# A change to a kernel

A Trainium2 kernel in raw Bass. Each change is traced through the code before it is run; then its result is given, and at the end why.

## The inputs

The reference program's inputs, by name, type and shape:

~~~text
L0_attn_x: float32 [8, 512, 128]
L0_attn_W_q: float32 [128, 128]
L0_attn_b_q: float32 [128]
L0_attn_W_k: float32 [128, 128]
L0_attn_b_k: float32 [128]
L0_attn_W_v: float32 [128, 128]
L0_attn_b_v: float32 [128]
L0_attn_W_o: float32 [128, 128]
L0_attn_b_o: float32 [128]
L0_attn_rel_k_table: float32 [5, 8]
L0_attn_rel_v_table: float32 [5, 8]
L0_ffn_Wqkv: float32 [6, 128, 3072]
L0_ffn_q_scale: float32 [6, 64]
L0_ffn_k_scale: float32 [6, 64]
L0_ffn_Wo: float32 [6, 1024, 128]
L0_ffn_ln_g: float32 [6, 128]
L0_ffn_ln_b: float32 [6, 128]
L0_ffn_W1: float32 [6, 128, 682]
L0_ffn_b1: float32 [6, 682]
L0_ffn_W2: float32 [6, 341, 128]
L0_ffn_b2: float32 [6, 128]
~~~

## The kernel

This version passes the check below. Parts that the changes do not touch are left out, as marked.

~~~python
from contextlib import ExitStack
import numpy as np
import concourse.bass as bass
from concourse import mybir
from concourse.alu_op_type import AluOpType as ALU
F32 = mybir.dt.float32
F32R = mybir.dt.float32r
BF16 = mybir.dt.bfloat16
I32 = mybir.dt.int32
ACT = mybir.ActivationFunctionType
X = mybir.AxisListType.X
P = 128
B, N, D = 8, 512, 128
TPS = N // P
H = 16
HA = D // H
HB = 64
INNER = H * HB
W = 32
NW = P // W
PAIRS = H // 2
# ... lines 22 to 25 left out
SCALE_A = float(np.float32(1.0) / np.sqrt(np.float32(HA)))
RSQRT_SEED = float(0x5F3759DF)
HB1 = HB + 1
C_ID = 0
# ... lines 30 to 34 left out
C_PART = C_NEAR + H
# ... lines 36 to 57 left out
    first = (np.arange(P)[:, None] < W) & (k2 < W)
# ... lines 59 to 62 left out
    copy = np.arange(P) // HA % 4
# ... lines 64 to 70 left out
def rsqrt_steps(dve, sem, count, y, x, half_x, tmp):
    def step(instruction):
        nonlocal count
        count = count + 1
        instruction.then_inc(sem, 1)
    step(dve.tensor_scalar(y.bitcast(I32), x.bitcast(I32), 1, None, ALU.arith_shift_right))
    dve.wait_ge(sem, count)
    step(dve.tensor_scalar(y.bitcast(I32), y.bitcast(I32), -1.0, RSQRT_SEED, ALU.mult, ALU.add))
    step(dve.tensor_scalar(half_x, x, -0.5, None, ALU.mult))
    for _ in range(3):
        dve.wait_ge(sem, count)
        step(dve.tensor_tensor(tmp, y, y, ALU.mult))
        dve.wait_ge(sem, count)
        step(dve.tensor_tensor(tmp, tmp, half_x, ALU.mult))
# ... lines 85 to 91 stand in the diff
        NT = B * TPS
        stats = sb("n_stats", [P, NT, 6])
        mv = sb("n_mv", [P, NT, 2])
        var = sb("n_var", [P, NT])
# ... lines 96 to 110 stand in the diff
            pool.wait_ge(const_in, 16)
            pool.tensor_copy(rank["id_bf"][:], rank["const"][:, C_ID:C_ID + P]).then_inc(const_made, 1)
            pool.tensor_copy(rank["mask_bf"][:], rank["const"][:, C_MQ:C_NEAR]).then_inc(const_made, 1)
# ... lines 114 to 121 stand in the diff
                    dve.wait_ge(stats_made, NT)
                dve.bn_aggr(mv[:, i, :], stats[:, i, :]).then_inc(mv_made, 1)
            dve.wait_ge(mv_made, NT)
            dve.tensor_scalar(var[:], mv[:, :, 1], eps, None, ALU.add).then_inc(chain, 1)
            dve.wait_ge(chain, 1)
            rsqrt_steps(dve, chain, 1, rstd[:], var[:], half_x[:], tmp[:])
            dve.wait_ge(chain, 1 + RSQRT_OPS)
            for i in range(NT):
# ... lines 130 to 136 stand in the diff
        G = 4
        NG = H // G
        w_pad = sb("a_w_pad", [P, 2, H, 4, HA])
        b_pad = sb("a_b_pad", [P, 2, NG])
        b_low = sb("a_b_low", [P, 2, NG])
# ... lines 142 to 144 left out
        bias = sb("a_bias", [P, 4, D])
        rel = sb("a_rel", [P, 2, 3, HA])
        kv_bias = sb("a_kv_bias", [P, 2, 3, D])
# ... lines 148 to 150 left out
        qkT = sb("a_qkT", [P, 2, NG, N], F32R)
        high = sb("a_high", [P, 2, N], F32R)
        lowT = sb("a_lowT", [P, 2, N])
        va = sb("a_va", [P, TPS, H, 32])
        sumsT = sb("a_sumsT", [P, NG, P])
        near = sb("a_near", [P, 5, TPS, D])
# ... lines 157 to 172 left out
        S = ctx.enter_context(nc.psum_tensor("a_S", [P, 4, 512], F32))
        PT = ctx.enter_context(nc.psum_tensor("a_PT", [P, 2, 512], F32))
        O = ctx.enter_context(nc.psum_tensor("a_O", [P, NG, P], F32))
        M = ctx.enter_context(nc.psum_tensor("a_M", [P, 512], F32))
        SUMS, TURNED, Y = slice(0, 9 * H), slice(160, 160 + P), slice(288, 288 + D)
        ident = rank["const"][:, C_ID:C_ID + P]
        part = rank["const"][:, C_PART:C_PART + 4]
# ... lines 180 to 188 left out
        split_ready = sem("a_split_ready")
        qkT_ready = sem("a_qkT_ready")
        near_mm = sem("a_near_mm")
        near_ready = sem("a_near_ready")
# ... lines 193 to 203 left out
        d01_ready, p01_ready = sem("a_d01_ready"), sem("a_p01_ready")
# ... lines 205 to 216 stand in the diff
                for g in range(G):
                    rows = slice(32 * g + HA * r, 32 * g + HA * (r + 1))
                    for i, b in enumerate((bq, bk)):
                        sp.dma_start(b_pad[rows, i, :], b.rearrange("(n g d) -> g d n", g=G, d=HA)[g],
                                     allow_slow_non_contiguous=True).then_inc(par_in, 16)
                    sp.dma_start(r_pad[rows, :], rel_k[0:1, :].rearrange("a d -> d a"),
                                 allow_slow_non_contiguous=True).then_inc(par_in, 16)
            for i, w in enumerate((Wq, Wk, Wv)):
                sp.dma_start(w_all[:, D * i:D * (i + 1)], w).then_inc(par_in, 16)
            sp.dma_start(wo[:], Wo).then_inc(par_in, 16)
            for i, b in enumerate((bq, bk, bv, bo)):
# ... lines 228 to 233 stand in the diff
                sp.dma_start(xo[:], x[bass.ds(s, 1), :, :].rearrange("a (t p) d -> p (a t) d", p=P)).then_inc(xo_in, 16)
            load_xa(0)
            load_xo(0)
            with sp.Fori(1, B) as s:
                sp.wait_ge(turned, s)
                load_xa(s)
                sp.wait_ge(seq_done, s * TPS + 1)
                load_xo(s)
        PAR = 16 * (4 * (2 + 3 * G) + 3 + 1 + 4 + 2)
        @block.gpsimd
        def _(pool):
            pool.memset(xT[:, 0:1], 0.0).then_inc(zeroed, 1)
            pool.memset(va[:, :, :, HA:HA + 1], 1.0).then_inc(zeroed, 1)
            pool.memset(va[:, :, :, HA + 1:], 0.0).then_inc(zeroed, 1)
            pool.wait_ge(par_in, PAR)
            for i in range(2):
                for r in range(3):
                    pool.tensor_tensor(kv_bias[:, i, r, :].rearrange("p (h d) -> p h d", h=H),
                                       bias[:, 1 + i, :].rearrange("p (h d) -> p h d", h=H),
                                       bc(rel[:, i, r, :], 1, H), ALU.add).then_inc(bias_made, 1)
            pool.tensor_tensor(b_pad[:, 1, :], b_pad[:, 1, :], r_pad[:].broadcast_to([P, NG]), ALU.add).then_inc(bias_made, 1)
            pool.wait_ge(bias_made, 7)
            pool.tensor_tensor(b_low[:], b_pad[:], bc(part[:, 0:2], 2, NG), ALU.mult).then_inc(bias_made, 1)
            with pool.Fori(0, B) as s:
                pool.wait_ge(xo_in, 16 * s + 16)
                pool.tensor_tensor(xo[:], xo[:], bc(bias[:, 3, :], 1, TPS), ALU.add).then_inc(bias_made, 1)
                pool.wait_ge(near_ready, 6 * TPS * (s + 1))
                for i in range(2):
                    pool.tensor_tensor(prod[:, i, :, :], near[:, 0, :, :], near[:, 1 + i, :, :], ALU.mult).then_inc(prods, 1)
                for qt in range(TPS):
                    u = s * TPS + qt
                    pool.wait_ge(p01_ready, u + 1)
                    for i in range(2):
                        pool.tensor_tensor(pv_near[:, i, :].rearrange("p (h d) -> p h d", h=H),
                                           near[:, 3 + i, qt, :].rearrange("p (h d) -> p h d", h=H),
                                           bc(p01[:, i, :], 2, HA), ALU.mult).then_inc(pool_chain, 1)
                    pool.tensor_tensor(p_sum[:], p01[:, 0, :], p01[:, 1, :], ALU.add).then_inc(pool_chain, 1)
                    pool.wait_ge(pool_chain, 4 * u + 2)
                    pool.tensor_tensor(pv_near[:, 0, :], pv_near[:, 0, :], pv_near[:, 1, :], ALU.add).then_inc(pool_chain, 1)
        @block.tensor
        def _(pe):
            def near_products(s, qt):
                if qt >= 2:
                    pe.wait_ge(near_ready, 6 * (s * TPS + qt - 1))
                pe.matmul(S[:, 2 + qt % 2, 0:3 * D], xT[:, 1 + P * qt:1 + P * (qt + 1)], w_all[:], start=True, stop=True)
                pe.matmul(PT[:, qt % 2, 0:2 * D], xT[:, P * qt:P * (qt + 1)], w_all[:, D:3 * D],
                          start=True, stop=True).then_inc(near_mm, 1)
# ... lines 281 to 319 left out
            def turn_sums(s, qt):
# ... lines 321 to 324 left out
                for g in range(NG):
                    last = pe.matmul(M[:, 36 * g:36 * (g + 1)], sumsT[:, g, :], keep, start=True, stop=True,
                                     skip_group_check=True)
# ... lines 328 to 336 left out
            with pe.Fori(0, B) as s:
                pe.wait_ge(xa_in, 16 * s + 16)
                for t in range(TPS):
# ... lines 340 to 350 stand in the diff
                                  xT[:, 1:N + 1], start=True, stop=True).then_inc(proj, 1)
                pe.wait_ge(qkT_ready, 2 * NG * s + 2 * NG)
                pe.wait_ge(near_ready, 6 * TPS * (s + 1))
# ... lines 354 to 425 left out
        def _(dve):
# ... lines 427 to 436 left out
            def normalize(s, qt):
# ... lines 438 to 447 left out
                dve.tensor_tensor(on[:].rearrange("p (h d) -> p h d", h=H),
                                  num[:].rearrange("p (h d) -> p h d", h=H), bc(rden[:], 2, HA),
                                  ALU.mult).then_inc(fin, 1)
            def add_output(s, qt):
                dve.wait_ge(y_mm, s * TPS + qt + 1)
                if qt == 0:
# ... lines 454 to 478 stand in the diff
                                      X, ALU.add).then_inc(s01_ready, 1)
                dve.wait_ge(s01_ready, 2 * s + 2)
                dve.tensor_tensor(s01[:, 1, 0, :], s01[:, 1, 0, :], near_mask, ALU.add).then_inc(sm_ready, 1)
# ... lines 482 to 508 left out
def windowed_layers(nc, Wqkv, qs, ks, Wout, ln_g, ln_b, W1, b1, W2, b2, state, total, rank, out):
    with ExitStack() as ctx:
        sb = lambda n, s, d=F32: ctx.enter_context(nc.sbuf_tensor(n, s, d))
        sem = lambda n: ctx.enter_context(nc.semaphore(n))
# ... lines 513 to 520 left out
        gbc = sb("gbc", [P, 2])
# ... lines 522 to 534 left out
        va = sb("va", [P, 2, 2, PAIRS, HB1])
# ... lines 536 to 547 left out
        xf = sb("xf", [P, 2, TPS, D])
        fsf = sb("fsf", [P, 2, N + 1])
        cen, sqf = t2[:, 0, :].rearrange("p (a n) -> p a n", a=2), t2[:, 1, :].rearrange("p (a n) -> p a n", a=2)
        var, rstd = sb("f_var", [P, 2 * TPS]), sb("f_rstd", [P, 2 * TPS])
        half_v, f_tmp = sb("f_half", [P, 2 * TPS]), sb("f_tmp", [P, 2 * TPS])
        fh, fl = sb("fh", [P, 2, N], F32R), sb("fl", [P, 2, N], F32R)
        gel = sq[:, 0, :].rearrange("p (a n) -> p a n", a=2)
        xr = sq[:, 1, :].rearrange("p (a t d) -> p a t d", a=2, t=TPS)
        PS = ctx.enter_context(nc.psum_tensor("PS", [P, 8, 512], F32))
        ident = rank["const"][:, C_ID:C_ID + P]
        id_bf, mask_bf, mean_w = rank["id_bf"], rank["mask_bf"], rank["mean_w"]
        mask_q = {t: mask_bf[:, 2 * W * (t == 0):2 * W * (t == 0) + 2 * W] for t in range(TPS)}
        RN_OPS = RSQRT_OPS + 1
        FFW_IN = 16 * (1 + 3 * 3 + 2 + 1)
# ... lines 562 to 565 left out
        raw_in, wout_in, scale_in, ffw_in = sem("raw_in"), sem("wout_in"), sem("scale_in"), sem("ffw_in")
        x_in = [sem(f"x_in{t}") for t in range(TPS)]
        vs_in = [sem("vs_in0"), sem("vs_in1")]
        xf_in = [sem("xf_in0"), sem("xf_in1")]
        xr_in = [sem("xr_in0"), sem("xr_in1")]
        out_done = sem("out_done")
        hi_made, lo_made, rope_made = sem("hi_made"), sem("lo_made"), sem("rope_made")
# ... lines 573 to 576 left out
        q_mm, k_mm, v_mm = sem("q_mm"), sem("k_mm"), sem("v_mm")
# ... lines 578 to 592 left out
        xf_begun = sem("xf_begun")
# ... lines 594 to 600 left out
        attn_done = sem("attn_done")
        ft_mm, fsf_made, mean_mm, cen_made = sem("ft_mm"), sem("fsf_made"), sem("mean_mm"), sem("cen_made")
        sqf_made, var_mm, f_chain, rb_mm = sem("sqf_made"), sem("var_mm"), sem("f_chain"), sem("rb_mm")
        xn_made, fh_made, fl_made, b2_made = sem("xn_made"), sem("fh_made"), sem("fl_made"), sem("b2_made")
# ... lines 605 to 607 left out
        ffn_done = sem("ffn_done")
        totaled = sem("totaled")
        block = ctx.enter_context(nc.Block())
# ... lines 611 to 618 left out
        def number(lay, s, t):
# ... lines 620 to 627 stand in the diff
        @block.sync
        def _(sp):
            def load_attention(lay):
                sp.dma_start(w_raw, Wqkv[bass.ds(lay, 1), :, :].rearrange("a c n -> (a c) n")).then_inc(raw_in, 16)
                sp.dma_start(w_out[:], Wout[bass.ds(lay, 1), :, :].rearrange("a (j p) d -> p (a j) d", p=P)).then_inc(wout_in, 16)
# ... lines 633 to 638 left out
            def load_ffn(lay):
                sp.dma_start(w1_raw[:], W1[bass.ds(lay, 1), :, :].rearrange("a c n -> (a c) n")).then_inc(ffw_in, 16)
                for j, (o, w) in enumerate(FC):
                    sp.dma_start(w2[0:w, j, :], W2[bass.ds(lay, 1), o:o + w, :].rearrange("a c n -> (a c) n")).then_inc(ffw_in, 16)
                    for i in range(2):
                        sp.dma_start(b1c[0:w, i, j:j + 1],
                                     b1[bass.ds(lay, 1), FF * i + o:FF * i + o + w].rearrange("a c -> c a"),
                                     allow_slow_non_contiguous=True).then_inc(ffw_in, 16)
                for i, v in enumerate((ln_g, ln_b)):
                    sp.dma_start(gbc[:, i:i + 1], v[bass.ds(lay, 1), :].rearrange("a c -> c a"),
                                 allow_slow_non_contiguous=True).then_inc(ffw_in, 16)
                sp.dma_start(b2r[:], b2[bass.ds(lay, 1), :].broadcast_to([P, D])).then_inc(ffw_in, 16)
# ... lines 651 to 656 stand in the diff
                    if 0 in ages:
                        if t == 0:
                            sp.wait_ge(ffn_done, lay * B + s + 1)
                        sp.wait_ge(attn_done, T + 1)
                        src = state[:, bass.ds(s, 1), t, :].rearrange("p a d -> p (a d)")
                        sp.dma_start(xcur[:, t, :], src).then_inc(x_in[t], 16)
                    if 1 in ages:
                        sp.wait_ge(v_made, 2 * T)
                        sp.wait_ge(pv_mm, T)
                        now, last = tm % 2, 1 - tm % 2
                        for par in range(2):
                            r = 2 * W * par
                            for to, tile, at, n in [(r, last, P - W, W)] + [(r + W, now, 0, W)]:
                                sp.dma_start(vs[to:to + n, now, 0, :, :], va[at:at + n, tile, par, :, :]).then_inc(vs_in[now], 16)
                            for w in range(1, NW):
                                k = placed(par, w)
                                if k is not None:
# ... lines 674 to 689 stand in the diff
                    for a in range(2):
# ... lines 691 to 697 stand in the diff
                layer(lay, True)
# ... lines 699 to 704 left out
        def _(pool):
# ... lines 706 to 710 left out
            def layer(lay):
# ... lines 712 to 735 left out
                def norm(i):
                    for a in range(2):
                        pool.wait_ge(cen_made, lay * B + i * 2 + a + 1)
                        pool.tensor_tensor(sqf[:, a, :], cen[:, a, :], cen[:, a, :], ALU.mult).then_inc(sqf_made, 1)
                def step(old, new):
                    if new is not None:
                        norm(new)
                    pool.wait_ge(ffw_in, FFW_IN * lay + FFW_IN)
# ... lines 744 to 750 stand in the diff
        def _(pe):
            def split_matmul(out, hi, lo, w_hi, w_lo):
# ... lines 753 to 759 stand in the diff
                last.then_inc(done, 1)
            def turn_tile(i, bank, t, done):
                for j in range(PAIRS):
                    last = pe.transpose(PS[:, bank + j // 4, P * (j % 4):P * (j % 4 + 1)],
                                        t1[:, t % 2, i, P * j:P * (j + 1)], ident)
                last.then_inc(done, 1)
            def score_pairs(t, pairs):
                for pair in pairs:
                    for w in range(NW):
                        last = pe.matmul(PS[W * w:W * (w + 1), 6 + pair // 4, P * (pair % 4):P * (pair % 4 + 1)],
# ... lines 770 to 773 left out
            def slot(lay, s, t, ages):
                T = number(lay, s, t)
                (s1, tile1), (s2, tile2) = before(s, t, 1), before(s, t, 2)
                if 0 in ages:
# ... lines 778 to 780 left out
                    pe.transpose(PS[:, 3, 0:P], xcur[:, t, :], ident).then_inc(xt_mm, 1)
                if 3 in ages:
                    pe.wait_ge(oT_made, 2 * T)
                    for pair in range(PAIRS):
# ... lines 785 to 794 stand in the diff
                    pe.wait_ge(qn_made, T)
                    turn_tile(0, 4, tile1, qt_mm)
                    if 2 in ages:
                        pe.wait_ge(e_made, 2 * (T - 1))
                    pe.wait_ge(kn_made, T)
                    turn_tile(1, 6, tile1, kt_mm)
# ... lines 801 to 807 stand in the diff
                    for c in range(2):
                        pe.wait_ge(pw_made, 2 * (T - 2) + c + 1)
                        for j in range(4):
# ... lines 811 to 816 stand in the diff
                    pe.wait_ge(carried, T)
                    for par in range(2):
                        pe.matmul(PS[:, 6 + par, :], id_bf[:], bc(mask_q[tile1], 1, PAIRS),
                                  start=True, stop=False, skip_group_check=True)
                    score_pairs(tile1, range(0, 2))
                if 2 in ages:
# ... lines 823 to 825 left out
                    for c, done in enumerate((pv_half, pv_mm)):
# ... lines 827 to 829 left out
                        for pair in range(4 * c, 4 * (c + 1)):
                            for par in range(2):
                                rows = slice(2 * W * par, 2 * W * (par + 1))
                                for w in range(NW):
                                    k = placed(par, w)
                                    v = va[rows, tile2 % 2, par, pair, :] if k is None else vs[rows, tile2 % 2, k, pair, :]
                                    last = pe.matmul(PS[W * w:W * (w + 1), 2 * c + par, HB1 * (pair % 4):HB1 * (pair % 4 + 1)],
# ... lines 837 to 842 stand in the diff
                    if 0 in ages:
                        pe.wait_ge(v_made, 2 * T + 2)
                    pe.wait_ge(on_made, 2 * T)
                    for c in range(2):
                        for j in range(4):
                            last = pe.transpose(PS[:, 4 + c, P * j:P * (j + 1)],
                                                on[:, 4 * c + j, :, :].rearrange("p r d -> p (r d)"), ident)
# ... lines 850 to 877 stand in the diff
                    if j == 0:
                        pe.wait_ge(fl_made, U + 1)
                    for k, (sem_read, done) in enumerate(((gel_made, g_mm), (h_made, a_mm))):
                        bank = 2 + (6 * a + 2 * j + k) % 4
# ... lines 882 to 884 left out
                def output(i, a):
                    pe.wait_ge(h_made, 3 * (lay * B + i * 2 + a) + 4)
                    for t in range(TPS):
                        for j, (o, w) in enumerate(FC):
# ... lines 889 to 932 stand in the diff
                if 0 in ages:
# ... lines 934 to 968 left out
                if 0 in ages:
# ... lines 970 to 974 left out
                        act.wait_ge(vs_in[1], VS_IN * (lay * (B * 2) + s * 2))
# ... lines 976 to 981 stand in the diff
                        act.wait_ge(y_mm, T)
# ... lines 983 to 996 stand in the diff
                            act.wait_ge(g_mm, C + 1)
# ... lines 998 to 1009 stand in the diff
                act.wait_ge(ffw_in, FFW_IN * lay + FFW_IN)
                copy(w1_hi[:], w1_raw[:]).then_inc(hi1_made, 1)
# ... lines 1012 to 1017 stand in the diff
                p = t % 2
                if 0 in ages:
                    dve.wait_ge(xsf_made, 3 * T + 3)
                    dve.wait_ge(v_mm, T + 1)
# ... lines 1022 to 1054 left out
                if 2 in ages:
                    for c in range(2):
# ... lines 1057 to 1061 left out
                        o = PS[:, 2 * c:2 * c + 2, 0:4 * HB1].rearrange("p r (j e) -> p r j e", e=HB1)
                        pairs = slice(4 * c, 4 * (c + 1))
                        dve.reciprocal(rden[:, :, pairs], o[:, :, :, HB]).then_inc(rden_made, 1)
# ... lines 1065 to 1070 stand in the diff
                    dve.tensor_scalar(ss[:], ss[:], 1e-24, None, ALU.max).then_inc(rn_chain, 1)
# ... lines 1072 to 1099 stand in the diff
                    dve.wait_ge(a_mm, 3 * U + j + 1)
                    dve.wait_ge(gel_made, 3 * U + j + 2)
                    dve.scalar_tensor_tensor(hT[0:w, a, j, :], PS[0:w, 2 + (6 * a + 2 * j + 1) % 4, :],
                                             b1c[0:w, 0, j:j + 1], gel[0:w, (3 * a + j) % 2, :],
                                             ALU.add, ALU.mult).then_inc(h_made, 1)
                def finish(i, a):
                    U = lay * B + i * 2 + a
                    dve.wait_ge(y2_mm, U + 1)
                    dve.wait_ge(b2_made, U + 1)
# ... lines 1109 to 1138 stand in the diff
                                         (ft_mm, 2))):
                dve.memset(credit[:, i:i + 1], 0.0).then_inc(target, n)
            with dve.Fori(0, LAYERS) as lay:
                dve.wait_ge(rope_made, 4 * lay + 4)
                for i in range(3):
                    dve.wait_ge(hi_made, 3 * lay + i + 1)
# ... lines 1145 to 1152 stand in the diff
                dve.tensor_tensor(total[:, s, :, :], total[:, s, :, :], state[:, s, :, :], ALU.add).then_inc(totaled, 1)
def build(nc, x, Wq, bq, Wk, bk, Wv, bv, Wo, bo, rel_k, rel_v, Wqkv, qs, ks, Wout, ln_g, ln_b,
          W1, b1, W2, b2, const, out, only=None):
    with ExitStack() as ctx:
        sb = lambda n, s, d=F32: ctx.enter_context(nc.sbuf_tensor(n, s, d))
        state = sb("state", [P, B, TPS, D])
# ... lines 1159 to 1166 stand in the diff
                def _(sp):
                    sp.dma_start(out.rearrange("s (t p) d -> p (s t) d", p=P), total[:].rearrange("p s t d -> p (s t) d")).then_inc(z, 16)
                    sp.wait_ge(z, 16)
# ... lines 1170 to 1186 left out
~~~

## The check

Each version is built for the chip and then run in the instruction-level simulator with its race detector on. The run must end, and the outputs must be finite and agree with the reference within bounds. A version can fail by a data race, a semaphore race, a deadlock, NaN or inf, wrong values, a read of memory that it has not written, or a refusal by the build. The simulator fills memory that was never written with NaN and refuses most reads of bytes that still belong to an earlier tile. The race detector takes semaphore waits and drains, with what follows from them, as order. Queue order serves between TensorE's matmuls and transposes, except in the row-tile case below; on another engine it does not order a compute instruction's write after an earlier compute instruction's read, whatever the distance. It also counts as data races, when nothing orders them, two engines on one PSUM bank and 32-partition quadrant, reads included; two matmuls from different row tiles of one tiling mode into one bank and quadrant; and two Pool instructions in which different Q7 cores both read or both write the same 16 partitions, the cores being counted from each operand's start partition. A wait on an engine's compute instruction covers its earlier compute instructions. Most reads of SBUF or PSUM bytes last written under another tensor's name are refused, padding included.

## Change 1, to the kernel above

~~~diff
--- before.py
+++ after.py
@@ -85,7 +85,7 @@
         dve.wait_ge(sem, count)
         step(dve.scalar_tensor_tensor(y, tmp, 1.5, y, ALU.add, ALU.mult))
 RSQRT_OPS = 3 + 3 * 3
-def norm_and_constants(nc, x, const, state, rank, eps):
+def norm_and_constants(nc, x, const, state, rank, eps, load_next):
     with ExitStack() as ctx:
         sb = lambda n, s, d=F32: ctx.enter_context(nc.sbuf_tensor(n, s, d))
         sem = lambda n: ctx.enter_context(nc.semaphore(n))
@@ -96,15 +96,17 @@
         half_x = sb("n_half", [P, NT])
         tmp = sb("n_tmp", [P, NT])
         rstd = sb("n_rstd", [P, NT])
-        x_in, const_in = sem("n_x_in"), sem("n_const_in")
+        x_in, const_in = [sem(f"n_x_in{s}") for s in range(B)], sem("n_const_in")
         const_made, chain, stats_made, mv_made, normed = (
             sem("n_const_made"), sem("n_chain"), sem("n_stats_made"), sem("n_mv_made"), sem("n_normed"))
         tiles = state[:].rearrange("p s t d -> p (s t) d")
         block = ctx.enter_context(nc.Block())
         @block.sync
         def _(sp):
-            sp.dma_start(tiles, x.rearrange("s (t p) d -> p (s t) d", p=P)).then_inc(x_in, 16)
+            for s in range(B):
+                sp.dma_start(state[:, s, :, :], x[s].rearrange("(t p) d -> p t d", p=P)).then_inc(x_in[s], 16)
             sp.dma_start(rank["const"][:], const).then_inc(const_in, 16)
+            load_next(sp)
         @block.gpsimd
         def _(pool):
             pool.memset(rank["mean_w"][:], 1.0 / D).then_inc(const_made, 1)
@@ -114,8 +116,9 @@
             pool.wait_ge(const_made, 3)
         @block.vector
         def _(dve):
-            dve.wait_ge(x_in, 16)
             for i in range(NT):
+                if i % TPS == 0:
+                    dve.wait_ge(x_in[i // TPS], 16)
                 dve.bn_stats(stats[:, i, :], tiles[:, i, :]).then_inc(stats_made, 1)
             for i in range(NT):
                 if i == 0:
@@ -130,7 +133,7 @@
                 dve.tensor_scalar(tiles[:, i, :], tiles[:, i, :], mv[:, i, 0:1], rstd[:, i:i + 1],
                                   ALU.subtract, ALU.mult).then_inc(normed, 1)
             dve.wait_ge(normed, NT)
-def relative_attention(nc, x, Wq, bq, Wk, bk, Wv, bv, Wo, bo, rel_k, rel_v, state, total, rank):
+def relative_attention(nc, x, const, Wq, bq, Wk, bk, Wv, bv, Wo, bo, rel_k, rel_v, state, total, rank):
     with ExitStack() as ctx:
         sb = lambda n, s, d=F32: ctx.enter_context(nc.sbuf_tensor(n, s, d))
         sem = lambda n: ctx.enter_context(nc.semaphore(n))
@@ -205,12 +208,7 @@
         pool_chain = sem("a_pool_chain")
         fin = sem("a_fin")
         on_T, oT_ready, y_mm = sem("a_on_T"), sem("a_oT_ready"), sem("a_y_mm")
-        block = ctx.enter_context(nc.Block())
-        NPAIR = TPS * PAIRS
-        def region(qt):
-            return (0, P, 1) if qt == 0 else (P * qt - 1, P + 1, 0)
-        @block.sync
-        def _(sp):
+        def load_parameters(sp):
             for r in range(4):
                 for i, w in enumerate((Wq, Wk)):
                     sp.dma_start(w_pad[:, i, :, r, :], w.rearrange("c (h d) -> c h d", h=H)).then_inc(par_in, 16)
@@ -228,6 +226,13 @@
                 sp.dma_start(bias[:, i, :], bc(b, 0, P)).then_inc(par_in, 16)
             for i, r in enumerate((rel_k, rel_v)):
                 sp.dma_start(rel[:, i, :, :], bc(r[0:3, :], 0, P)).then_inc(par_in, 16)
+        norm_and_constants(nc, x, const, state, rank, 1e-5, load_parameters)
+        block = ctx.enter_context(nc.Block())
+        NPAIR = TPS * PAIRS
+        def region(qt):
+            return (0, P, 1) if qt == 0 else (P * qt - 1, P + 1, 0)
+        @block.sync
+        def _(sp):
             def load_xa(s):
                 sp.dma_start(xa[:], state[:, bass.ds(s, 1), :, :].rearrange("p a t d -> p (a t) d")).then_inc(xa_in, 16)
             def load_xo(s):
@@ -340,11 +345,11 @@
                     last = pe.transpose(PT[:, 0, P * t:P * (t + 1)], xa[:, t, :], ident)
                 last.then_inc(turned, 1)
                 pe.wait_ge(xT_ready, s + 1)
-                for qt in range(TPS):
-                    near_products(s, qt)
                 for i in range(2):
                     for g in range(NG):
                         c = i * NG + g
+                        if 1 <= c <= TPS:
+                            near_products(s, c - 1)
                         if c >= 2:
                             pe.wait_ge(split_ready, 2 * (2 * NG * s + c - 1))
                         pe.matmul(S[:, c % 2, :], w_pad[:, i, G * g:G * (g + 1), :, :].rearrange("p h r d -> p (h r d)"),
@@ -454,25 +459,29 @@
                     dve.wait_ge(bias_made, 8 + 1 + s)
                 dve.tensor_tensor(total[:, bass.ds(s, 1), qt, :], M[:, Y].unsqueeze(1),
                                   xo[:, qt, :].unsqueeze(1), ALU.add).then_inc(seq_done, 1)
+            def near_biases(s, qt):
+                dve.wait_ge(near_mm, s * TPS + qt + 1)
+                a, b = S[:, 2 + qt % 2, :], PT[:, qt % 2, :]
+                for i, src, bia in ((0, a[:, 0:D], bias[:, 0, :]),
+                                    (1, a[:, D:2 * D], kv_bias[:, 0, 2, :]),
+                                    (2, b[:, 0:D], kv_bias[:, 0, 1, :]),
+                                    (3, a[:, 2 * D:3 * D], kv_bias[:, 1, 2, :]),
+                                    (4, b[:, D:2 * D], kv_bias[:, 1, 1, :])):
+                    dve.tensor_tensor(near[:, i, qt, :], src, bia, ALU.add).then_inc(near_ready, 1)
+                dve.tensor_tensor(va[:, qt, :, 0:HA], a[:, 2 * D:3 * D].rearrange("p (h d) -> p h d", h=H),
+                                  kv_bias[:, 1, 0, :].rearrange("p (h d) -> p h d", h=H),
+                                  ALU.add).then_inc(near_ready, 1)
+            def join_parts(s, c):
+                i, g = divmod(c, NG)
+                dve.wait_ge(split_ready, 2 * (2 * NG * s + c + 1))
+                dve.scalar_tensor_tensor(qkT[:, i, g, :], high[:, c % 2, :].bitcast(F32), part[:, 2 + i:3 + i], lowT[:, c % 2, :],
+                                         ALU.mult, ALU.add).then_inc(qkT_ready, 1)
             dve.memset(rden[:], 0.0).then_inc(seq_done, 1)
             with dve.Fori(0, B) as s:
-                for qt in range(TPS):
-                    dve.wait_ge(near_mm, s * TPS + qt + 1)
-                    a, b = S[:, 2 + qt % 2, :], PT[:, qt % 2, :]
-                    for i, src, bia in ((0, a[:, 0:D], bias[:, 0, :]),
-                                        (1, a[:, D:2 * D], kv_bias[:, 0, 2, :]),
-                                        (2, b[:, 0:D], kv_bias[:, 0, 1, :]),
-                                        (3, a[:, 2 * D:3 * D], kv_bias[:, 1, 2, :]),
-                                        (4, b[:, D:2 * D], kv_bias[:, 1, 1, :])):
-                        dve.tensor_tensor(near[:, i, qt, :], src, bia, ALU.add).then_inc(near_ready, 1)
-                    dve.tensor_tensor(va[:, qt, :, 0:HA], a[:, 2 * D:3 * D].rearrange("p (h d) -> p h d", h=H),
-                                      kv_bias[:, 1, 0, :].rearrange("p (h d) -> p h d", h=H),
-                                      ALU.add).then_inc(near_ready, 1)
                 for c in range(2 * NG):
-                    i, g = divmod(c, NG)
-                    dve.wait_ge(split_ready, 2 * (2 * NG * s + c + 1))
-                    dve.scalar_tensor_tensor(qkT[:, i, g, :], high[:, c % 2, :].bitcast(F32), part[:, 2 + i:3 + i], lowT[:, c % 2, :],
-                                             ALU.mult, ALU.add).then_inc(qkT_ready, 1)
+                    if 1 <= c <= TPS:
+                        near_biases(s, c - 1)
+                    join_parts(s, c)
                 for i in range(2):
                     dve.wait_ge(prods, 2 * s + i + 1)
                     dve.tensor_reduce(s01[:, i, :, :], prod[:, i, :, :].rearrange("p t (h d) -> p t h d", h=H),
@@ -620,8 +629,7 @@
             return lay * (B * TPS) + s * TPS + t
         def before(s, t, n=1):
             return (s, t - n) if t >= n else (s - 1, t - n + TPS)
-        def feed_forward(eng, begin, step):
-            begin(0)
+        def feed_forward(eng, step):
             with eng.Fori(0, B // 2 - 1) as i:
                 step(i, i + 1)
             step(B // 2 - 1, None)
@@ -651,6 +659,13 @@
             def layer(lay, prefetch):
                 sp.wait_ge(ffn_done, lay * B + B)
                 load_ffn(lay)
+                def source(i, a):
+                    return state[:, bass.ds(i * 2 + a, 1), :, :].rearrange("p a t d -> p (a t) d")
+                def load(i):
+                    sp.sem_inc(xf_begun, 1)
+                    for a in range(2):
+                        sp.wait_ge(ft_mm, lay * B + i * 2 + a + 1)
+                        sp.dma_start(xf[:, a, :, :], source(i, a)).then_inc(xf_in[a], 16)
                 def slot(lay, s, t, ages):
                     T = number(lay, s, t)
                     sm, tm = before(s, t)
@@ -674,16 +689,11 @@
                                     sp.dma_start(vs[r:r + 2 * W, now, k, :, :],
                                                  va[W * (w - 1):W * (w + 1), now, par, :, :]).then_inc(vs_in[now], 16)
                 attention(sp, lay, slot)
+                sp.wait_ge(attn_done, lay * (B * TPS) + 2 * TPS + TPS)
+                load(0)
                 if prefetch:
                     sp.wait_ge(attn_done, lay * (B * TPS) + B * TPS + TPS)
                     load_attention(lay + 1)
-                def source(i, a):
-                    return state[:, bass.ds(i * 2 + a, 1), :, :].rearrange("p a t d -> p (a t) d")
-                def load(i):
-                    sp.sem_inc(xf_begun, 1)
-                    for a in range(2):
-                        sp.wait_ge(ft_mm, lay * B + i * 2 + a + 1)
-                        sp.dma_start(xf[:, a, :, :], source(i, a)).then_inc(xf_in[a], 16)
                 def step(old, new):
                     if new is not None:
                         load(new)
@@ -691,7 +701,7 @@
                         sp.wait_ge(ffn_done, lay * B + old * 2 + a + B - 1)
                         sp.dma_start(xr[:, a, :, :], source(old, a)).then_inc(xr_in[a], 16)
                 sp.wait_ge(attn_done, lay * (B * TPS) + B * TPS + TPS)
-                feed_forward(sp, load, step)
+                feed_forward(sp, step)
             sp.wait_ge(made, 5)
             load_attention(0)
             with sp.Fori(0, LAYERS - 1) as lay:
@@ -744,7 +754,8 @@
                     for a in range(2):
                         pool.wait_ge(xr_in[a], 16 * (lay * (B // 2) + old) + 16)
                         pool.tensor_tensor(xr[:, a, :, :], xr[:, a, :, :], bc(b2r[:], 1, TPS), ALU.add).then_inc(b2_made, 1)
-                feed_forward(pool, norm, step)
+                norm(0)
+                feed_forward(pool, step)
             with pool.Fori(0, LAYERS) as lay:
                 layer(lay)
         @block.tensor
@@ -753,7 +764,9 @@
                 pe.matmul(out, hi, w_hi, start=True, stop=False)
                 pe.matmul(out, lo, w_hi, start=False, stop=False)
                 return pe.matmul(out, hi, w_lo, start=False, stop=True)
-            def project(i, bank, t, done):
+            def project(lay, i, bank, t, done, first):
+                if first:
+                    pe.wait_ge(lo_made, 3 * lay + i + 1)
                 for c in range(2):
                     cols = slice(INNER * i + 512 * c, INNER * i + 512 * (c + 1))
                     last = split_matmul(PS[:, bank + c, :], xh[:, t % 2, :], xl[:, t % 2, :], w_hi[:, cols], w_lo[:, cols])
@@ -785,10 +798,13 @@
                         last = pe.matmul(PS[:, 4, 0:D], oT[:, pair, :], w_out[:, pair, :],
                                          start=(pair == 0), stop=(pair == PAIRS - 1))
                     last.then_inc(y_mm, 1)
+                if list(ages) == [3]:
+                    for a in range(2):
+                        variance(lay, 0, a, 6)
                 if 0 in ages:
                     pe.wait_ge(xl_made, T + 3)
-                    project(0, 0, t, q_mm)
-                    project(1, 2, t, k_mm)
+                    project(lay, 0, 0, t, q_mm, 1 not in ages)
+                    project(lay, 1, 2, t, k_mm, 1 not in ages)
                 if 1 in ages:
                     pe.wait_ge(v_made, 2 * T)
                     pe.wait_ge(attn_done, T + 2)
@@ -801,7 +817,7 @@
                 if 0 in ages:
                     if 1 in ages:
                         pe.wait_ge(qT_made, 2 * T)
-                    project(2, 4, t, v_mm)
+                    project(lay, 2, 4, t, v_mm, 1 not in ages)
                 if 2 in ages:
                     if 0 in ages:
                         pe.wait_ge(t_made, 4 * T + 2)
@@ -811,6 +827,9 @@
                             last = pe.transpose(PS[:, c, P * j:P * (j + 1)],
                                                 pw[:, 8 * c + 2 * j:8 * c + 2 * j + 2, :].rearrange("p r k -> p (r k)"), ident)
                         last.then_inc(pt_mm, 1)
+                if list(ages) == [2, 3]:
+                    for a in range(2):
+                        turn(lay, 0, a, 6 + a)
                 if 1 in ages:
                     pe.wait_ge(qT_made, 2 * T)
                     pe.wait_ge(kT_made, 4 * T)
@@ -837,6 +856,9 @@
                                                      pT[rows, pair, W * w:W * (w + 1)], v, start=True, stop=True,
                                                      skip_group_check=True)
                         last.then_inc(done, 1)
+                if list(ages) == [2, 3]:
+                    for a in range(2):
+                        mean(lay, 0, a, 6 + a)
                 if 1 in ages:
                     score_pairs(tile1, range(2, 5))
                 if 2 in ages:
@@ -850,28 +872,28 @@
                         last.then_inc(ot_mm, 1)
                 if 1 in ages:
                     score_pairs(tile1, range(5, PAIRS)).then_inc(s_mm, 1)
+            def turn(lay, i, a, bank):
+                pe.wait_ge(xf_in[a], 16 * (lay * (B // 2) + i) + 16)
+                pe.wait_ge(ffn_done, lay * B + i * 2 + a + B - 3)
+                for t in range(TPS):
+                    last = pe.transpose(PS[:, bank, P * t:P * (t + 1)], xf[:, a, t, :], ident)
+                last.then_inc(ft_mm, 1)
+            def mean(lay, i, a, bank):
+                pe.wait_ge(fsf_made, 2 * (lay * B + i * 2 + a) + 2)
+                pe.matmul(PS[:, bank, :], mean_w[:], fsf[:, a, 0:N], start=True, stop=True).then_inc(mean_mm, 1)
+            def variance(lay, i, a, bank):
+                pe.wait_ge(sqf_made, lay * B + i * 2 + a + 1)
+                for t in range(TPS):
+                    last = pe.matmul(PS[:, bank, TPS * a + t:TPS * a + t + 1], sqf[:, a, P * t:P * (t + 1)], mean_w[:, 0:1],
+                                     start=True, stop=True, skip_group_check=True)
+                last.then_inc(var_mm, 1)
+            def spread(lay, i, a, bank):
+                pe.wait_ge(f_chain, (lay * (B // 2) + i + 1) * RN_OPS)
+                for t in range(TPS):
+                    last = pe.matmul(PS[:, bank, P * t:P * (t + 1)], rstd[:, TPS * a + t:TPS * a + t + 1].broadcast_to([P, P]),
+                                     ident, start=True, stop=True, skip_group_check=True)
+                last.then_inc(rb_mm, 1)
             def feed(lay):
-                def turn(i, a):
-                    pe.wait_ge(xf_in[a], 16 * (lay * (B // 2) + i) + 16)
-                    pe.wait_ge(ffn_done, lay * B + i * 2 + a + B - 3)
-                    for t in range(TPS):
-                        last = pe.transpose(PS[:, (0, 6)[a], P * t:P * (t + 1)], xf[:, a, t, :], ident)
-                    last.then_inc(ft_mm, 1)
-                def mean(i, a):
-                    pe.wait_ge(fsf_made, 2 * (lay * B + i * 2 + a) + 2)
-                    pe.matmul(PS[:, (1, 7)[a], :], mean_w[:], fsf[:, a, 0:N], start=True, stop=True).then_inc(mean_mm, 1)
-                def variance(i, a):
-                    pe.wait_ge(sqf_made, lay * B + i * 2 + a + 1)
-                    for t in range(TPS):
-                        last = pe.matmul(PS[:, 1, TPS * a + t:TPS * a + t + 1], sqf[:, a, P * t:P * (t + 1)], mean_w[:, 0:1],
-                                         start=True, stop=True, skip_group_check=True)
-                    last.then_inc(var_mm, 1)
-                def spread(i, a):
-                    pe.wait_ge(f_chain, (lay * (B // 2) + i + 1) * RN_OPS)
-                    for t in range(TPS):
-                        last = pe.matmul(PS[:, (1, 7)[a], P * t:P * (t + 1)], rstd[:, TPS * a + t:TPS * a + t + 1].broadcast_to([P, P]),
-                                         ident, start=True, stop=True, skip_group_check=True)
-                    last.then_inc(rb_mm, 1)
                 def hidden(i, a, j):
                     U = lay * B + i * 2 + a
                     o, w = FC[j]
@@ -889,44 +911,45 @@
                             last = pe.matmul(PS[:, (0, 6)[a], P * t:P * (t + 1)], hT[0:w, a, j, P * t:P * (t + 1)],
                                              w2[0:w, j, :], start=(j == 0), stop=(j == 2), skip_group_check=True)
                     last.then_inc(y2_mm, 1)
-                def begin(new):
-                    for stage in (turn, mean, variance, spread):
-                        stage(new, 0)
-                        stage(new, 1)
                 def step(old, new):
-                    def both(stage):
+                    def both(stage, banks):
                         if new is not None:
-                            stage(new, 0)
-                            stage(new, 1)
-                    both(turn)
+                            for a in range(2):
+                                stage(lay, new, a, banks[a])
+                    both(turn, (0, 6))
                     hidden(old, 0, 0)
                     hidden(old, 0, 1)
                     pe.wait_ge(fl_made, lay * B + old * 2 + 2)
-                    both(mean)
+                    both(mean, (1, 7))
                     hidden(old, 0, 2)
                     hidden(old, 1, 0)
-                    both(variance)
+                    both(variance, (1, 1))
                     output(old, 0)
                     hidden(old, 1, 1)
                     hidden(old, 1, 2)
-                    both(spread)
+                    both(spread, (1, 7))
                     output(old, 1)
+                for a in range(2):
+                    spread(lay, 0, a, 6 + a)
                 pe.wait_ge(attn_done, lay * (B * TPS) + B * TPS + TPS)
                 pe.wait_ge(hi1_made, lay + 1)
                 pe.wait_ge(lo1_made, lay + 1)
                 pe.wait_ge(ffw_in, FFW_IN * lay + FFW_IN)
-                feed_forward(pe, begin, step)
+                feed_forward(pe, step)
             pe.wait_ge(made, 5)
             with pe.Fori(0, LAYERS) as lay:
                 pe.wait_ge(ffn_done, lay * B + B)
-                pe.wait_ge(hi_made, 3 * lay + 3)
-                pe.wait_ge(lo_made, 3 * lay + 3)
                 pe.wait_ge(wout_in, 16 * lay + 16)
                 attention(pe, lay, slot)
                 feed(lay)
         @block.scalar
         def _(act):
             copy = lambda o, i: act.activation(o, i, ACT.Copy)
+            def shift(lay, i, banks):
+                for a in range(2):
+                    act.wait_ge(ft_mm, lay * B + i * 2 + a + 3)
+                    copy(fsf[0:64, a, 0:N], PS[0:64, banks[a], :]).then_inc(fsf_made, 1)
+                    copy(fsf[64:P, a, 1:N + 1], PS[64:P, banks[a], :]).then_inc(fsf_made, 1)
             def slot(lay, s, t, ages):
                 T = number(lay, s, t)
                 p = t % 2
@@ -976,6 +999,8 @@
                     for c in range(2):
                         copy(va[:, p, :, 4 * c:4 * (c + 1), 0:HB],
                              PS[:, 4 + c, :].rearrange("p (j r d) -> p r j d", j=4, r=2)).then_inc(v_made, 1)
+                if list(ages) == [2, 3]:
+                    shift(lay, 0, (6, 7))
                 if 2 in ages:
                     for c in range(2):
                         act.wait_ge(ot_mm, 2 * T - 1 + c)
@@ -983,14 +1008,9 @@
                         copy(oT[:, 4 * c:4 * (c + 1), :],
                              PS[:, 4 + c, :].rearrange("p (j q) -> p j q", j=4)).then_inc(oT_made, 1)
             def feed(lay):
-                def shift(i):
-                    for a in range(2):
-                        act.wait_ge(ft_mm, lay * B + i * 2 + a + 3)
-                        copy(fsf[0:64, a, 0:N], PS[0:64, (0, 6)[a], :]).then_inc(fsf_made, 1)
-                        copy(fsf[64:P, a, 1:N + 1], PS[64:P, (0, 6)[a], :]).then_inc(fsf_made, 1)
                 def step(old, new):
                     if new is not None:
-                        shift(new)
+                        shift(lay, new, (0, 6))
                     for a in range(2):
                         for j, (o, w) in enumerate(FC):
                             C = (lay * B + old * 2 + a) * 3 + j
@@ -998,12 +1018,11 @@
                             act.wait_ge(h_made, C)
                             act.activation(gel[0:w, (3 * a + j) % 2, :], PS[0:w, 2 + (6 * a + 2 * j) % 4, :], ACT.Gelu,
                                            bias=b1c[0:w, 1, j:j + 1]).then_inc(gel_made, 1)
-                feed_forward(act, shift, step)
+                feed_forward(act, step)
             act.wait_ge(made, 5)
             copy(credit[:, 15:16], zeros[:, 0, 0:1]).then_inc(gel_made, 1)
             with act.Fori(0, LAYERS) as lay:
                 act.wait_ge(raw_in, 16 * lay + 16)
-                act.wait_ge(ffn_done, lay * B + B)
                 for i in range(3):
                     copy(w_hi[:, INNER * i:INNER * (i + 1)], w_raw[:, INNER * i:INNER * (i + 1)]).then_inc(hi_made, 1)
                 attention(act, lay, slot)
@@ -1012,6 +1031,28 @@
                 feed(lay)
         @block.vector
         def _(dve):
+            def center(lay, i, a, bank):
+                U = lay * B + i * 2 + a
+                dve.wait_ge(fsf_made, 2 * U + 2)
+                dve.wait_ge(mean_mm, U + 1)
+                dve.tensor_tensor(cen[:, a, :], fsf[:, a, 0:N], PS[:, bank, :], ALU.subtract).then_inc(cen_made, 1)
+            def deviations(lay, i, bank):
+                V = lay * (B // 2) + i
+                dve.wait_ge(var_mm, lay * B + i * 2 + 2)
+                dve.tensor_scalar(var[:], PS[:, bank, 0:2 * TPS], 1e-5, None, ALU.add).then_inc(f_chain, 1)
+                dve.wait_ge(f_chain, V * RN_OPS + 1)
+                rsqrt_steps(dve, f_chain, V * RN_OPS + 1, rstd[:], var[:], half_v[:], f_tmp[:])
+            def norm(lay, i, a, bank):
+                U = lay * B + i * 2 + a
+                dve.wait_ge(rb_mm, U + 1)
+                dve.wait_ge(ffw_in, FFW_IN * lay + FFW_IN)
+                dve.tensor_tensor(cen[:, a, :], cen[:, a, :], PS[:, bank, :], ALU.mult).then_inc(xn_made, 1)
+                dve.wait_ge(xn_made, 2 * U + 1)
+                dve.tensor_scalar(cen[:, a, :], cen[:, a, :], gbc[:, 0:1], gbc[:, 1:2], ALU.mult, ALU.add).then_inc(xn_made, 1)
+                dve.wait_ge(xn_made, 2 * U + 2)
+                dve.tensor_copy(fh[:, a, :], cen[:, a, :]).then_inc(fh_made, 1)
+                dve.wait_ge(fh_made, U + 1)
+                dve.tensor_tensor(fl[:, a, :], cen[:, a, :], fh[:, a, :].bitcast(F32), ALU.subtract).then_inc(fl_made, 1)
             def slot(lay, s, t, ages):
                 T = number(lay, s, t)
                 s3, tile3 = before(s, t, 3)
@@ -1065,6 +1106,9 @@
                         dve.wait_ge(rden_made, 2 * (T - 2) + c + 1)
                         dve.tensor_tensor(on[:, pairs, :, :].rearrange("p j r d -> p r j d"), o[:, :, :, 0:HB],
                                           bc(rden[:, :, pairs], 3, HB), ALU.mult).then_inc(on_made, 1)
+                if list(ages) == [2, 3]:
+                    for a in range(2):
+                        center(lay, 0, a, 6 + a)
                 if 0 in ages:
                     dve.wait_ge(ss_made, 2 * T + 2)
                     dve.wait_ge(kn_made, T)
@@ -1072,28 +1116,6 @@
                     dve.wait_ge(rn_chain, T * RN_OPS + 1)
                     rsqrt_steps(dve, rn_chain, T * RN_OPS + 1, rn[:], ss[:], half_ss[:], rn_tmp[:])
             def feed(lay):
-                def center(i, a):
-                    U = lay * B + i * 2 + a
-                    dve.wait_ge(fsf_made, 2 * U + 2)
-                    dve.wait_ge(mean_mm, U + 1)
-                    dve.tensor_tensor(cen[:, a, :], fsf[:, a, 0:N], PS[:, (1, 7)[a], :], ALU.subtract).then_inc(cen_made, 1)
-                def deviations(i):
-                    V = lay * (B // 2) + i
-                    dve.wait_ge(var_mm, lay * B + i * 2 + 2)
-                    dve.tensor_scalar(var[:], PS[:, 1, 0:2 * TPS], 1e-5, None, ALU.add).then_inc(f_chain, 1)
-                    dve.wait_ge(f_chain, V * RN_OPS + 1)
-                    rsqrt_steps(dve, f_chain, V * RN_OPS + 1, rstd[:], var[:], half_v[:], f_tmp[:])
-                def norm(i, a):
-                    U = lay * B + i * 2 + a
-                    dve.wait_ge(rb_mm, U + 1)
-                    dve.wait_ge(ffw_in, FFW_IN * lay + FFW_IN)
-                    dve.tensor_tensor(cen[:, a, :], cen[:, a, :], PS[:, (1, 7)[a], :], ALU.mult).then_inc(xn_made, 1)
-                    dve.wait_ge(xn_made, 2 * U + 1)
-                    dve.tensor_scalar(cen[:, a, :], cen[:, a, :], gbc[:, 0:1], gbc[:, 1:2], ALU.mult, ALU.add).then_inc(xn_made, 1)
-                    dve.wait_ge(xn_made, 2 * U + 2)
-                    dve.tensor_copy(fh[:, a, :], cen[:, a, :]).then_inc(fh_made, 1)
-                    dve.wait_ge(fh_made, U + 1)
-                    dve.tensor_tensor(fl[:, a, :], cen[:, a, :], fh[:, a, :].bitcast(F32), ALU.subtract).then_inc(fl_made, 1)
                 def hidden(i, a, j):
                     U = lay * B + i * 2 + a
                     o, w = FC[j]
@@ -1109,30 +1131,24 @@
                     dve.tensor_tensor(state[:, bass.ds(i * 2 + a, 1), :, :].rearrange("p a t d -> p (a t) d"),
                                       PS[:, (0, 6)[a], :].rearrange("p (t d) -> p t d", t=TPS),
                                       xr[:, a, :, :], ALU.add).then_inc(ffn_done, 1)
-                def begin(new):
-                    center(new, 0)
-                    center(new, 1)
-                    deviations(new)
-                    norm(new, 0)
-                    norm(new, 1)
                 def step(old, new):
                     hidden(old, 0, 0)
                     hidden(old, 0, 1)
                     if new is not None:
-                        center(new, 0)
-                        center(new, 1)
+                        center(lay, new, 0, 1)
+                        center(lay, new, 1, 7)
                     hidden(old, 0, 2)
                     hidden(old, 1, 0)
                     if new is not None:
-                        deviations(new)
+                        deviations(lay, new, 1)
                     finish(old, 0)
                     hidden(old, 1, 1)
                     hidden(old, 1, 2)
                     if new is not None:
-                        norm(new, 0)
-                        norm(new, 1)
+                        norm(lay, new, 0, 1)
+                        norm(lay, new, 1, 7)
                     finish(old, 1)
-                feed_forward(dve, begin, step)
+                feed_forward(dve, step)
             dve.wait_ge(made, 5)
             for i, (target, n) in enumerate(((xl_made, 2), (v_mm, 2), (pv_mm, 2), (attn_done, 4), (h_made, 1), (ffn_done, B),
                                          (oT_made, 4), (on_made, 2), (y_mm, 2), (ot_mm, 2), (qt_mm, 1), (kt_mm, 1),
@@ -1145,8 +1161,11 @@
                     cols = slice(INNER * i, INNER * (i + 1))
                     dve.tensor_tensor(w_lo[:, cols], w_raw[:, cols], w_hi[:, cols].bitcast(F32), ALU.subtract).then_inc(lo_made, 1)
                 attention(dve, lay, slot)
+                deviations(lay, 0, 6)
                 dve.wait_ge(hi1_made, lay + 1)
                 dve.tensor_tensor(w1_lo[:], w1_raw[:], w1_hi[:].bitcast(F32), ALU.subtract).then_inc(lo1_made, 1)
+                for a in range(2):
+                    norm(lay, 0, a, 6 + a)
                 feed(lay)
             dve.wait_ge(ffn_done, LAYERS * B + B)
             for s in range(B):
@@ -1159,8 +1178,7 @@
         total = sb("total", [P, B, TPS, D])
         rank = {"const": sb("constants", [P, NCONST]), "id_bf": sb("id_bf", [P, P], BF16),
                 "mask_bf": sb("mask_bf", [P, C_NEAR - C_MQ], BF16), "mean_w": sb("mean_w", [P, P])}
-        norm_and_constants(nc, x, const, state, rank, 1e-5)
-        relative_attention(nc, x, Wq, bq, Wk, bk, Wv, bv, Wo, bo, rel_k, rel_v, state, total, rank)
+        relative_attention(nc, x, const, Wq, bq, Wk, bk, Wv, bv, Wo, bo, rel_k, rel_v, state, total, rank)
         if only == "A":
             with nc.semaphore("z") as z, nc.Block() as block:
                 @block.sync
~~~

### Trace

1. The hunks, in order.
 - `norm_and_constants` takes `load_next`; `x_in` becomes eight semaphores, one load per sequence; DVE waits every fourth tile.
 - The parameter loads become `load_parameters`, issued by SP in the norm block, which now nests inside `relative_attention`.
 - PE `near_products` and DVE `near_biases` are interleaved with the projections (S banks 0 to 3, PT, `near`, `va`, `qkT`).
 - `feed_forward` loses `begin`.
 - SP `load(0)` moves ahead of the prefetch and waits for 12 on `attn_done`.
 - Pool calls `norm(0)` directly.
 - PE `project` waits on `lo_made`; the two block waits go.
 - PE `turn`, `mean`, `variance` for pair 0 move into slots [2,3] and [3], and `spread` to the head of `feed`, all on banks 6 and 7 (they were 0, 1, 6 and 7).
 - ACT `shift` moves into slot [2,3]; its `ffn_done` wait goes.
 - DVE `center` moves into slot [2,3], `deviations` before `w1_lo`, `norm` after it.

2. Norm loads. For i=0, 4, ..., 28, DVE waits for 16 on `x_in[0]` to `x_in[7]`. Each semaphore has one DMA, so 16 means that sequence has landed; tiles 4s to 4s+3 are `state[:, s]`. The statistics read nothing early. The parameter DMAs write tensors of the outer stack while the `n_` tensors sit in the inner one, so they do not share bytes; Pool later waits `par_in` at `PAR`. The extra live space is small: `n_stats` is 768 bytes per partition, `n_mv` 256, and the small ones 128 each.

3. Does the interleaving in `relative_attention` form a cycle? PE: c=0 projects to S bank 0; c=1 runs near 0 (S bank 2, PT bank 0), then S bank 1; c=2 runs near 1 (banks 3 and 1); c=3 runs near 2 after `near_ready` 6(4s+1); c=4 runs near 3 after 6(4s+2). DVE: join 0, biases 0, join 1, biases 1, and so on. Biases 0 need only near 0, issued at c=1, and join 0 needs only the split of c=0. At c=3, PE waits for biases 0, which stand ahead of anything needing c=3. No cycle appears.
 PT bank 0 also holds the turned input; `pe.wait_ge(xT_ready, s + 1)` comes before near 0. Join 0 now precedes the `near_mm` wait and overwrites `qkT`, which the last sequence's scores read. It still waits for split 0, made from a projection that PE issues after those scores, and a wait on an engine's compute instruction covers its earlier compute instructions. That closes the write.

4. `project`. In slot [0] of each layer, i=0, 1, 2 wait for `lo_made` at 3*lay+1, +2, +3. DVE makes `w_lo` for part i after waiting `hi_made` 3*lay+i+1, so the one wait covers both halves. ACT without the `ffn_done` wait overwrites `w_hi` after `raw_in` 16*lay+16; for lay ≥ 1 that load follows SP's wait for all `attn_done` of the previous layer, hence its projections and their reads. The declaration of `w_hi` is left out, so any aliasing is not judged.

5. `load(0)`. `attn_done` carries a credit of 4; 32*lay + 12 means eight tiles of this layer are finished, i.e. sequences 0 and 1, exactly what is loaded. `ft_mm` has credit 2; the waits lay*B+1 and +2 mean that the turns two back are complete, so `xf` is free. SP reaches this after its own slots, and nothing PE does before `turn` in slot [2,3] depends on a later SP step.

6. Pair 0 inside the attention tail. In slot [2,3], are banks 6 and 7 free of scores? PE has passed `pw_made` 2*(T-2)+1 and +2 for this tile, both halves of the softmax weights, before `turn`. The lines of the exponentials are left out, but these weights follow from the scores. `turn` writes banks 6 and 7; ACT reads them after `ft_mm` U+3 (credit 2 plus turn U); `mean` waits `fsf_made` 2U+2, both copies, then overwrites; DVE `center` waits `mean_mm` U+1.
 In slot [3], `variance` writes bank 6 for both a. It waits `sqf_made` U+1, which Pool issues after `cen_made`, so the bank 6 read of `center` a=0 is over. `deviations` waits `var_mm` at lay*B+2. `spread` waits `f_chain` at the end of the rsqrt, so bank 6 has been read; bank 7 was freed by `center` a=1, through `sqf_made`. This chain holds.
 Cycle check: ACT `shift` needs only `turn`, PE `mean` needs `shift`, DVE `center` stands after `on` and needs `mean`, and PE then needs `on_made`. It moves on.

7. Leaving the tail: who reads banks 6 and 7 last? `spread` puts the scales of a=0 in bank 6 and of a=1 in bank 7. DVE then runs `norm(lay, 0, a, 6 + a)`, whose first instruction multiplies `cen[:, a, :]` by `PS[:, bank, :]`, reading the whole of bank 6 for a=0.
 PE after `spread` waits `attn_done` 32*lay+36, `hi1_made`, `lo1_made` and `ffw_in`, then enters `step(0, 1)`, whose first act is `both(turn, (0, 6))`: pair 1, a=0 into bank 0, a=1 into bank 6.
 Does a wait place that second turn after the norm read?
 - `lo1_made`: DVE's order is `deviations`, `w1_lo` with its increment, then `norm`. The increment precedes the read.
 - `ffn_done`: i=1, a=1 gives lay*B+2+1+B-3 = lay*B+B, the credit plus earlier layers; for lay=0 it is 8, met by the credit alone.
 - `xf_in[1]` at 16*(4*lay+1)+16: SP issues that load after `ft_mm` lay*B+4, i.e. turn (0,1), done in slot [2,3], and after `attn_done`. Neither follows `norm`.
 - `hidden` waits `fl_made`, but stands after both turns.
 So nothing holds the transposes into bank 6 behind DVE's read of it.

8. Was this ordered before? The old `begin` put `spread` in banks 1 and 7, while `turn` used 0 and 6, so the first step's turn touched neither bank being read. In the steady state `spread` still uses (1, 7). The conflict is confined to the first step of each layer, where bank 6 holds the a=0 scales. Bank 7 is next written by `mean` of pair 1, after `fl_made` lay*B+2, which follows both norms; that one is safe.

9. The PSUM page of the Trainium skill says that TensorE writing a bank while VectorE reads the same bank and quadrant is a collision, not arbitrated. Here both touch all four quadrants of bank 6. Turn a=1 can also replace scales not yet read, but the detector needs only the missing order.

10. Weighing. No cycle was found, and the parameter, `near`, `lo_made` and `load(0)` moves close. The bank 6 pair is unordered in layer 0, with every wait on the path printed. No earlier fault stands out, so the forecast is a data race between PE's turn for pair 1, a=1 and DVE's `norm` of pair 0, a=0.

Verdict before the run: it fails with a data race (chance of passing: 6 in 100).

### Result

The version failed with a data race.

~~~text
PsumBankConflict: PSUM bank conflict (core 0): PE WRITE(PS) and the earlier DVE READ(PS) both use PSUM bank 6, partitions 0-31, and nothing orders them: the earlier instruction is DVE instruction #2615 and engine PE is only synchronized with DVE instructions through #2614.
Prior Instruction I-7367 : DVE TensorTensor wait:S[ffw_in]>=R[DVE_tmp_7364] out=[dt.float32@t2_set:[[2048, 128], [1, 512]]] in=[dt.float32@t2_set:[[2048, 128], [1, 512]], dt.float32@PS_set+3072:[[4096, 128], [1, 512]]] op=AluOpType.mult  update:S[xn_made]++1
Current Instruction I-5362 :  PE Matmult wait:S[ffn_done]>=R[PE_tmp_5359] out=[dt.float32@PS_set+3072:[[4096, 128], [1, 128]]] in=[dt.float32@constants_set:[[1429, 128], [1, 128]], dt.float32@xf_set+512:[[1024, 128], [1, 128]]] start_tensor_calc=True stop_tensor_calc=True is_transpose=True tile_size=(128, 128) tile_position=(0, 0) 
~~~

## Trying a fix

Step 7 already found this fault. `PS_set+3072` is bank 6 (6 x 512), `xf_set+512` is a=1 of `turn`. DVE #2615 is `norm` of a=0; PE's order ends at #2614, likely the `w1_lo` subtraction behind `lo1_made`. Spreading and reading pair 0 in banks 1 and 7 repairs it.

~~~diff
--- before.py
+++ after.py
@@ -931,5 +931,5 @@
                     output(old, 1)
                 for a in range(2):
-                    spread(lay, 0, a, 6 + a)
+                    spread(lay, 0, a, (1, 7)[a])
                 pe.wait_ge(attn_done, lay * (B * TPS) + B * TPS + TPS)
                 pe.wait_ge(hi1_made, lay + 1)
@@ -1166,5 +1166,5 @@
                 dve.tensor_tensor(w1_lo[:], w1_raw[:], w1_hi[:].bitcast(F32), ALU.subtract).then_inc(lo1_made, 1)
                 for a in range(2):
-                    norm(lay, 0, a, 6 + a)
+                    norm(lay, 0, a, (1, 7)[a])
                 feed(lay)
             dve.wait_ge(ffn_done, LAYERS * B + B)
~~~

`turn` of pair 1 uses banks 0 and 6, which `norm` no longer reads; bank 6's last DVE read, `deviations`, precedes `f_chain`. Bank 1 is free: PE's `on_made` wait in slot [2,3] covers DVE's reads of its attention output. The next `mean` in banks 1 and 7 waits `fl_made`, after both norms. No count or space changes. What remains is a hidden fault in later layers, where left-out aliases of `w_hi` or `w_raw` matter. Chance of passing: 85 in 100.

The patched version passed the check.

The pass confirms that bank 6 was the only thing this check refused. It cures the fault: the a=0 scales leave the bank that the first `turn` of the loop writes, and no wait is added. Only a=0 moves, since `6 + a` was already 7 for a=1. `spread` stays ahead of the `attn_done` wait, so no printed overlap is given up. The patched version was not run on a chip. The copies out of bank 1 after the `pt_mm` transposes stand in left-out lines, so the try's claim that bank 1 is free rests partly on lines not shown; the pass bears it out for the checker.

## Why change 1 failed

The deciding rule is on the Trainium skill's PSUM page and in the check: two engines on one bank and quadrant need an order. A wait on `lo1_made` covers DVE through the instruction that increments it and no further, and `norm` comes after that one.

Before the change the banks protected these lines: the old `begin` had `spread` and `norm` on (1, 7), and the loop's first `turn` on (0, 6). On a chip an overlap raises a collision error and mostly gives the reader wrong data, and a turn landing first destroys the scales; how often that would happen was not measured.

The trace in hindsight. Step 7 decided it: it named the exact read and write and showed that `lo1_made` is incremented before `norm`. Step 8 found what had kept the two apart and rightly cleared bank 7. Recounted: `attn_done` 32*lay+36, `ffn_done` lay*B+B, `xf_in[1]` 16*(4*lay+1)+16 and `ft_mm` lay*B+4 all agree. Step 6 rested on left-out lines around the exponentials for banks 6 and 7 being free, and step 4 left the aliasing of `w_hi` open; the patched version keeps both places, and its pass settles them for the checker. Step 5 did not follow the `xf_begun` increment that moved ahead with `load(0)`; any lines that wait on it are left out, and the patched version passed with it there. The trace named no second fault, and the run of the patched version showed none.

To carry over. When a prologue stage is moved onto different PSUM banks, compare each new bank with the first writes of the loop that follows, and where another engine writes that bank and quadrant again, check that a wait covers the last read itself, not only an instruction that the reading engine issues before it.
